# A change to a kernel

A Trainium2 kernel in Tile. Each change is traced through the code before it is run; then its result is given, and at the end why.

## The inputs

The reference program's inputs, by name, type and shape:

~~~text
x: float32 [32, 128, 64, 64]
L0_conv_weight: float32 [128, 128, 3, 3]
L0_conv_kd1: float32 [1, 6, 32, 2, 2, 2]
L0_conv_kd2: float32 [1, 6, 32, 2, 2, 2]
L0_conv_k11: float32 [1, 6, 32, 2, 2, 2]
L0_conv_k12: float32 [1, 6, 32, 2, 2, 2]
L0_conv_k21: float32 [1, 6, 32, 2, 2, 2]
L0_conv_k22: float32 [1, 6, 32, 2, 2, 2]
L1_attn_Wk: float32 [128, 128]
L1_attn_bk: float32 [128]
L1_attn_Wv: float32 [128, 128]
L1_attn_bv: float32 [128]
L1_ffn_router_w: float32 [128, 8]
L1_ffn_router_b: float32 [8]
L1_ffn_expert_w: float32 [8, 128, 128]
L1_ffn_expert_b: float32 [8, 128]
~~~

## The kernel

This version passes the check below. Parts that the changes do not touch are left out, as marked.

~~~python
import heapq
import math
from contextlib import ExitStack
import concourse.bass as bass
import concourse.tile as tile
from concourse import mybir
from concourse.masks import make_identity
from concourse._compat import with_exitstack
F32 = mybir.dt.float32
AF = mybir.ActivationFunctionType
ALU = mybir.AluOpType
AX = mybir.AxisListType
PSUM = bass.MemoryType.PSUM
P = 128
# ... lines 15 to 17 left out
NE = 8
BIG = 3.0e38
class Plan:
    def __init__(self, room, quick=False):
        self.room, self.ops, self.quick = dict(room), [], quick
    def add(self, engine, us, due, run, after=(), take=(), free=(), late=0.0):
        self.ops.append((engine, us, due, run, tuple(after), tuple(take), tuple(free), late))
        return len(self.ops) - 1
    def run(self):
        ops, room = self.ops, self.room
        left = [len(set(o[4])) for o in ops]
        then = [[] for _ in ops]
# ... lines 30 to 91 left out
):
    nc = tc.nc
    B = x.shape[0]
# ... lines 95 to 97 left out
    SCALE = 1.0 / math.sqrt(float(B))
# ... lines 99 to 101 left out
    xf = dram.tile([B, P, n, 2 * n], F32, name="xf")
# ... lines 103 to 127 left out
    with ExitStack() as ph1:
# ... lines 129 to 137 left out
        made, xs, zs, vs, tile_of = {}, {}, {}, {}, {}
        on_pe = []
        def add(key, engine, us, at, run, after=(), take=(), free=(), late=0.0):
            after = [made[k] for k in after if k in made]
            if engine == "PE":
                after += on_pe[-1:]
            made[key] = plan.add(engine, us, SLOT * at, run, after, take, free, late)
            if engine == "PE":
                on_pe.append(made[key])
        lo, hi = slice(0, n), slice(n, P)
        def twiddles(m):
            def run():
                t = tile_of["tw", m] = bp.tile([P, 6, 2, 2, 2, n // 2], F32, tag="tw", name=f"tw{m}")
                for ax in range(2):
                    nc.sync.dma_start(
                        t[ax * n : (ax + 1) * n].rearrange("p a i j c d -> p (a i j c d)"),
                        tw[m, ax].rearrange("a i j c d -> (a i j c d)").partition_broadcast(n),
                    )
            return run
        def unit(m, eng):
            def run():
                cur = tile_of["bf", m] = bp.tile([P, 2, n], F32, tag="bf", bufs=2, name=f"bf{m}_in")
                eng.tensor_tensor(cur[:, 0, :], ident[:, 0:n], ident[:, n : 2 * n], ALU.add)
                if m == 1:
                    eng.tensor_copy(
                        cur[lo, 0, :].rearrange("p (k r) -> p r k", r=2), ident[lo, 0:n].rearrange("p (r k) -> p r k", r=2)
                    )
                eng.memset(cur[:, 1, :], 0.0)
            return run
        def level(m, idx, eng):
            def run():
                s = 1 << (idx if m == 2 else 5 - idx)
                t, cur = tile_of["tw", m], tile_of["bf", m]
                nxt = tile_of["bf", m] = bp.tile([P, 2, n], F32, tag="bf", bufs=2, name=f"bf{m}_{idx}")
                pr = bp.tile([P, 2, 2, 2, n], F32, tag="bp", name=f"bp{m}_{idx}")
                for j in range(2):
                    xj = cur.rearrange("p x (d j s) -> p x d j s", j=2, s=s)[:, :, :, j]
                    for c in range(2):
                        for i in range(2):
                            ti = t[:, idx, i, j, c, :].rearrange("p (d s) -> p d s", s=s).unsqueeze(1)
                            eng.tensor_tensor(
                                pr[:, j, c].rearrange("p x (d i s) -> p x d i s", i=2, s=s)[:, :, :, i],
                                ti.to_broadcast([P, 2, n // (2 * s), s]), xj, ALU.mult,
# ... lines 181 to 226 left out
            def run():
                wr = tile_of["wr", k] = fp.tile([P, 2, 4, 4, 32], F32, tag="f", name=f"wr{k}")
                nc.gpsimd.memset(wr, 0.0)
                for q, starts in ((0, (0, 64)), (1, (192, 256)), (2, (128, 320))):
                    for m in range(2):
                        src = tile_of["wm"][:, :, starts[m] + 16 * k : starts[m] + 16 * k + 16]
                        for t in range(2):
                            nc.gpsimd.tensor_copy(
                                wr[:, t, m : m + 3 : 2, :, q : q + 7 : 3].rearrange("i m g p -> i p g m"),
                                src[:, :, 8 * t : 8 * t + 8].rearrange("i p (g m) -> i p g m", g=4),
                            )
            return run
        def rows_turned(k):
            def run():
                pt = tile_of["pwr", k] = pp.tile([P, 2, 512], F32, tag="ps", name=f"pwr{k}")
                wr = tile_of["wr", k].rearrange("i t m g r -> i (t m) (g r)")
                for j in range(8):
                    nc.tensor.transpose(pt.rearrange("r u c -> r (u c)")[:, j * P : (j + 1) * P], wr[:, j, :], ident)
            return run
        def rows_out(k):
            def run():
                nc.vector.tensor_copy(
                    wst[:, 8 * k : 8 * k + 8, :].rearrange("r t i -> r (t i)"), tile_of["pwr", k].rearrange("r u c -> r (u c)")
                )
            return run
        def load(b, k):
            def run():
                if k == 0:
                    xs[b] = xp.tile([P, NPIX], F32, tag="x", name=f"x{b}")
                nc.sync.dma_start(xs[b][:, k * 512 : (k + 1) * 512], xv[b][:, k * 512 : (k + 1) * 512])
            return run
        def stats(b, k):
            def run():
                if k == 0:
                    tile_of["bs", b] = st.tile([P, 8, 6], F32, name=f"gbs{b}", tag="gbs", bufs=2)
                for j in range(2 * k, 2 * k + 2):
                    nc.vector.bn_stats(tile_of["bs", b][:, j, :], xs[b][:, j * 512 : (j + 1) * 512])
            return run
        def group_norm(b):
# ... lines 266 to 270 left out
                v["ps"] = pp.tile([P, 2, 512], F32, tag="ps", name=f"gps{b}")
                nc.tensor.matmul(v["ps"][:, 0, 0:1], gmean, v["mv"][:, 0:1], start=True, stop=True)
            def spread():
                ms, mv = st.tile([P, 4], F32, name=f"gms{b}", tag="gms", bufs=2), v["mv"]
                v["ms"] = ms
                nc.vector.tensor_copy(ms[:, 0:1], v["ps"][:, 0, 0:1])
                nc.vector.tensor_sub(ms[:, 1:2], mv[:, 0:1], ms[:, 0:1])
                nc.vector.scalar_tensor_tensor(ms[:, 2:3], ms[:, 1:2], ms[:, 1:2], mv[:, 1:2], ALU.mult, ALU.add)
            def variances():
                nc.tensor.matmul(v["ps"][:, 0, 1:2], gmean, v["ms"][:, 2:3], start=True, stop=True)
            def shifted():
                nc.vector.tensor_scalar_add(v["ms"][:, 3:4], v["ps"][:, 0, 1:2], GN_EPS)
            def power():
                v["rstd"] = st.tile([P, 1], F32, name=f"grstd{b}", tag="grstd", bufs=2)
                nc.gpsimd.tensor_tensor(v["rstd"], v["ms"][:, 3:4], mhalf[:, 0:1], ALU.pow)
                if b < 4:
                    v["nmr"] = st.tile([P, 1], F32, name=f"gnmr{b}", tag="gnmr", bufs=2)
                    nc.gpsimd.tensor_tensor(v["nmr"], v["ms"][:, 0:1], v["rstd"], ALU.mult)
                    nc.gpsimd.tensor_scalar_mul(v["nmr"], v["nmr"], -1.0)
            def scaled(k):
                def run():
                    part = xs[b][:, k * 1024 : (k + 1) * 1024]
                    if b < 4:
                        nc.scalar.activation(part, part, AF.Identity, bias=v["nmr"], scale=v["rstd"])
                        return
                    nc.vector.tensor_scalar(part, part, v["ms"][:, 0:1], v["rstd"], ALU.subtract, ALU.mult)
                return run
            return moments, means, spread, variances, shifted, power, [scaled(k) for k in range(4)]
        def turn_over(b, g):
            def run():
                ps = tile_of["pz", b, g] = pp.tile([P, 2, 512], F32, tag="ps", name=f"pz{b}_{g}")
                pv = ps.rearrange("w u (k c) -> w (u k) c", c=P)
                for k in range(8):
                    h = 2 * (8 * g + k)
                    nc.tensor.transpose(pv[:, k, :], xs[b][:, h * n : (h + 2) * n], ident)
            return run
        def turned(b, g, r):
            def run():
                if g == 0 and r == 0:
                    zs[b] = zp.tile([P, n, n], F32, tag="z", name=f"z{b}")
                pv = tile_of["pz", b, g].rearrange("w u (k c) -> w (u k) c", c=P)
                for half in range(2):
                    nc.scalar.copy(
                        zs[b][half * n : (half + 1) * n, :, 32 * r + 8 * g : 32 * r + 8 * g + 8],
                        pv[r * n : (r + 1) * n, :, half * n : (half + 1) * n].rearrange("w h c -> w c h"),
                    )
            return run
        def along_w(b, g):
            def run():
                ps = tile_of["pv", b, g] = pp.tile([P, 2, 512], F32, tag="ps", name=f"pv{b}_{g}")
                for k in range(8):
                    for half in range(2):
                        rows = slice(half * n, (half + 1) * n)
                        for r in range(2):
                            nc.tensor.matmul(
                                ps[r * n : (r + 1) * n, half, k * n : (k + 1) * n],
                                zs[b][rows, 8 * g + k, :], pw[rows, r, :], start=True, stop=True,
                            )
            return run
        def w_out(b, g):
            def run():
                if g == 0:
                    vs[b] = vp.tile([P, n, P], F32, tag="v", name=f"v{b}")
                nc.scalar.copy(
                    vs[b].rearrange("h w (a c) -> h w a c", a=2)[:, :, :, 8 * g : 8 * g + 8],
                    tile_of.pop(("pv", b, g)).rearrange("h a (c w) -> h w a c", w=n),
                )
            return run
        def along_h(b, g):
            def run():
                ps = tile_of["pf", b, g] = pp.tile([P, 2, 512], F32, tag="ps", name=f"pf{b}_{g}")
                pl = ps.rearrange("c u m -> c (u m)")
                for j in range(8):
                    nc.tensor.matmul(
                        pl[:, j * P : (j + 1) * P], vs[b][:, 8 * g + j, :], ph.rearrange("h r m -> h (r m)"),
                        start=True, stop=True,
                    )
            return run
        def h_out(b, g):
            def run():
                f = tile_of["f", b, g] = fp.tile([P, 8, 2 * n], F32, tag="f", name=f"f{b}_{g}")
                copy = nc.scalar.copy if g % 4 == 3 else nc.vector.tensor_copy
                copy(f.rearrange("c w m -> c (w m)"), tile_of.pop(("pf", b, g)).rearrange("c u m -> c (u m)"))
            return run
        def store(b, g):
            def run():
                f = tile_of.pop(("f", b, g))
                for k in range(0, 8, 4):
                    nc.sync.dma_start(xf[b, :, 8 * g + k : 8 * g + k + 4, :], f[:, k : k + 4])
# ... lines 360 to 366 left out
        def norm(b):
# ... lines 368 to 373 left out
            for k in range(4):
                add(("bn", b, k), "DVE", 1.4, at + 0.02 * k, stats(b, k), [("x", b, 2 * k), ("x", b, 2 * k + 1), ("nm", b - 2, 3)])
        def norm_on_pe(b, step):
            if not 0 <= b < B:
                return
            at = b - 0.9
            if step == 0:
                gn = tile_of["gn", b] = group_norm(b)
                add(("ag", b), "DVE", 0.4, at, gn[0], [("bn", b, k) for k in range(4)])
                add(("g1", b), "PE", 0.3, at, gn[1], [("ag", b)], ("ps",))
                add(("gm", b), "DVE", 0.7, at, gn[2], [("g1", b)])
            else:
                gn = tile_of.pop(("gn", b))
                add(("g2", b), "PE", 0.3, at, gn[3], [("gm", b)])
                add(("gr", b), "DVE", 0.25, at, gn[4], [("g2", b)], (), ("ps",))
                add(("gp", b), "POOL", 0.6 if b >= 4 else 1.6, at, gn[5], [("gr", b)])
                for k in range(4):
                    add(("nm", b, k), *(("DVE", 0.85) if b >= 4 else ("ACT", 1.05)), at + 0.01 * k, gn[6][k], [("gp", b)])
        def piece(kind, b, g, at):
            if not 0 <= b < B:
                return
            if kind == "pz":
                add(
                    ("pz", b, g), "PE", 1.0, at, turn_over(b, g), [("nm", b, k) for k in range(4)],
# ... lines 398 to 405 left out
            elif kind == "pv":
                add(
                    ("pv", b, g), "PE", 1.12, at, along_w(b, g),
                    [("zo", b, k, r) for k in range(4) for r in range(2)] + ["wi"], ("ps",),
                )
                add(
                    ("vo", b, g), "ACT", 1.02, at, w_out(b, g),
                    [("pv", b, g)] + [("pf", b - 2, k) for k in range(8)] + ([("vo", b, 0)] if g else []), (), ("ps",),
                )
            else:
                add(("pf", b, g), "PE", 1.95, at, along_h(b, g), [("vo", b, k) for k in range(8)], ("ps",))
                on_act = g % 4 == 3
                add(("fo", b, g), "ACT" if on_act else "DVE", 1.02 if on_act else 1.22, at, h_out(b, g), [("pf", b, g)], ("f",), ("ps",))
                add(("fs", b, g), "SP", 0.9, at, store(b, g), [("fo", b, g)], (), ("f",), 5.0)
        butterfly(1, "DVE", nc.vector, -0.5, 1.9)
        add("wi", "DVE", 1.2, -0.4, input_matrices, [("b1", 5)])
# ... lines 422 to 425 left out
        for s in range(B + 2):
            if s + 2 < B:
# ... lines 428 to 445 left out
            if s == 6:
                add("wr", "PE", 0.6, 6.0, weight_rows, [("b0", 5), "sel"], ("ps",))
                add("wd", "DVE", 0.8, 6.0, weight_matrices, ["wr"], (), ("ps",))
                butterfly(2, "POOL", nc.gpsimd, 7.0, 4.5)
                add("wo", "DVE", 1.2, 9.0, output_matrices, [("b2", 5)])
                add("wm", "SP", 0.5, 10.0, weight_taps, [("b2", 5)], (), (), 4.0)
            if 12 <= s < 16:
                k = s - 12
                add(("wr", k), "POOL", 5.0, s - 0.5, onto_rows(k), ["wm", ("pf", s - 3, 4)], ("f",))
                add(("wt", k), "PE", 1.1, s, rows_turned(k), [("wr", k)], ("ps",))
                add(("we", k), "DVE", 1.25, s, rows_out(k), [("wt", k)], (), ("ps", "f"))
        with tc.manual_schedule():
            plan.run()
    with ExitStack() as ph2:
# ... lines 460 to 466 left out
        NB = B // 4
        outs = [op.tile([P, n, n], F32, name=f"o{half}") for half in range(2)]
        plan = Plan({"l": 8, "s": 2, "c": 2, "f": 2, "g": 4, "m": 2, "o": 4})
        made, tile_of = {}, {}
        def add(key, engine, us, at, run, after=(), take=(), free=(), late=0.0):
            made[key] = plan.add(engine, us, at, run, [made[k] for k in after if k in made], take, free, late)
        def load(w, j):
            t = tile_of["l", w, j] = lp.tile([P, NB, 2, n], F32, tag="l", name=f"l{w}_{j}")
# ... lines 475 to 479 left out
        def spread(w, j, k):
            if j == 0 and k == 0:
                tile_of["s", w] = sp.tile([P, n, 3, B], F32, tag="s", name=f"s{w}")
# ... lines 483 to 492 left out
        def taps(w):
            c = tile_of["c", w] = cf.tile([P, n, 2], F32, tag="c", name=f"c{w}")
            a = tile_of.pop(("a", w))
            nc.gpsimd.tensor_tensor(c[:, :, 0], a[:, 0, 0, :], a[:, 1, 1, :], ALU.add)
            nc.gpsimd.tensor_tensor(c[:, :, 1], a[:, 1, 0, :], a[:, 0, 1, :], ALU.subtract)
        def weights(w, half, t):
            if t == 0:
                tile_of["f", w, half] = wf.tile([P, n, 2, n], F32, tag="f", name=f"f{w}_{half}")
            c = tile_of["c", w]
            pg = [gp.tile([P, 2, 512], F32, tag="g", name=f"g{w}_{half}_{t}_{k}") for k in range(2)]
# ... lines 503 to 512 left out
        def weights_out(w, half, t, k):
            o = 16 * t + 8 * k
            f = tile_of["f", w, half].rearrange("i h k o -> i (h k) o")[:, :, o : o + 8]
            copy = nc.vector.tensor_copy if k else nc.scalar.copy
            copy(f.rearrange("i m (g o) -> i m g o", g=2), tile_of["g", w, half, t][k].rearrange("i g (o m) -> i m g o", o=4))
        def mix(w, half, g, k):
            if k == 0:
                tile_of["m", w, half, g] = mp.tile([P, 16, n], F32, tag="m", name=f"m{w}_{half}_{g}")
            ps, s, f = tile_of["m", w, half, g], tile_of["s", w], tile_of["f", w, half]
            for q in range(8 * k, 8 * k + 8):
                for r in range(2):
                    for hh in range(2):
                        h = 32 * hh + 16 * g + q
                        nc.tensor.matmul(
                            ps[hh * n : (hh + 1) * n, q, :],
                            s[:, h].rearrange("i k b -> i (k b)")[:, B * r : B * r + n],
# ... lines 529 to 531 left out
        def mix_out(w, half, g, hh):
            h = 32 * hh + 16 * g
            copy = nc.vector.tensor_copy if hh else nc.scalar.copy
            copy(
# ... lines 536 to 544 left out
        def mixing(w, half, t, at):
# ... lines 546 to 548 left out
            add(
                ("m", w, half, t), "PE", 2.08, at, lambda: mix(w, half, g, k),
# ... lines 551 to 557 left out
            for hh in range(2):
                add(
                    ("mo", w, half, g, hh), "DVE" if hh else "ACT", 1.25 if hh else 1.05, at,
# ... lines 561 to 569 left out
        for w in range(n):
# ... lines 571 to 579 left out
            for half in range(2):
                for t in range(4):
# ... lines 582 to 584 left out
                    add(
                        ("g", w, half, t), "PE", 1.17, at, lambda w=w, half=half, t=t: weights(w, half, t),
# ... lines 587 to 589 left out
                    for k in range(2):
                        add(
                            ("go", w, half, t, k), "DVE" if k else "ACT", 1.25 if k else 1.05, at,
# ... lines 593 to 600 left out
    cps = ctx.enter_context(tc.tile_pool(name="cps", bufs=1, space=PSUM))
# ... lines 602 to 604 left out
    rp = ctx.enter_context(tc.tile_pool(name="rp", bufs=10))
    st = ctx.enter_context(tc.tile_pool(name="st", bufs=1))
    up = ctx.enter_context(tc.tile_pool(name="up", bufs=1))
    wp = ctx.enter_context(tc.tile_pool(name="wp", bufs=2))
# ... lines 609 to 616 left out
    bv_sb = ct.tile([1, P], F32, name="bv_sb")
    nc.scalar.dma_start(bv_sb, bv.unsqueeze(0))
    rb_sb = ct.tile([P, NE], F32, name="rb_sb")
    nc.scalar.dma_start(rb_sb, router_b.partition_broadcast(P))
    ew_sb = ct.tile([P, NE, P], F32, name="ew_sb")
    nc.scalar.dma_start(ew_sb, expert_w.rearrange("e d c -> d e c"))
    rank = ct.tile([P, NE], F32, name="rank")
    for e in range(NE):
        nc.gpsimd.memset(rank[:, e : e + 1], float(NE - e))
    ntok = ct.tile([1, 1], F32, name="ntok")
    nc.gpsimd.memset(ntok, float(NPIX))
    ones = ct.tile([P, P], F32, name="ones")
    nc.gpsimd.memset(ones, 1.0)
    NG = 4
    xg = [ct.tile([P, 4, P + 1], F32, name=f"xg{i}") for i in range(NG)]
    for t in xg:
        nc.gpsimd.memset(t[:, :, P : P + 1], 1.0)
    QX = P + 2 * NE
    prx = [ct.tile([P, QX], F32, name=f"prx{i}") for i in range(2)]
    for t in prx:
        nc.scalar.dma_start(t[:, P + NE : QX], router_w)
    rws = ct.tile([P, NE], F32, name="rws")
    tk = [ct.tile([P, NT, P], F32, name=f"tk{i}") for i in range(2)]
    u = up.tile([P, n, P], F32, name="u")
    with tc.tile_pool(name="prep", bufs=1) as prep:
        ebb = prep.tile([P, NE, P], F32, name="ebb")
        nc.scalar.dma_start(
            ebb.rearrange("p e c -> p (e c)"), expert_b.rearrange("e c -> (e c)").partition_broadcast(P)
        )
        om = prep.tile([P, P], F32, name="om")
        nc.gpsimd.memset(om, 1.0 / P)
        for half in range(2):
            es = slice(4 * half, 4 * half + 4)
            pe = eps.tile([P, 512], F32, tag="pe", name=f"pm{half}")
            nc.tensor.matmul(pe, om, ew_sb[:, es, :].rearrange("d e c -> d (e c)"), start=True, stop=True)
            nc.vector.scalar_tensor_tensor(
                ebb[:, es, :].rearrange("p e c -> p (e c)"), ebb[:, es, :].rearrange("p e c -> p (e c)"),
                1.0 / P, pe, ALU.mult, ALU.subtract,
            )
        nc.vector.tensor_add(ew_sb, ew_sb, ebb)
        pe = eps.tile([P, 512], F32, tag="pe", name="pms")
        nc.tensor.matmul(pe[:, 0:NE], ones, prx[0][:, P + NE : QX], start=True, stop=True)
        nc.vector.tensor_copy(rws, pe[:, 0:NE])
    plan = Plan({"cv": 1, "pe": 3, "tl": 3, "r": 10, "x": 2, "xg": NG, "xn": 2, "xT": 2, "tm": 2, "so": 2, "gate": 2})
    SLOT = 114.0
    SHIFT = {
        "ad": 0.75, "at": -0.21, "f": 0.63, "gt": 0.63, "h": -0.15, "ho": -1.5, "l": 0.63, "lg": 0.15,
        "m": -0.08, "na": -0.08, "pe": 0.49, "pg": -0.45, "pt": -0.03, "pwa": -0.08, "pwb": 0.15,
        "r": -0.33, "s": 0.1, "sa": 0.33, "so": -0.09, "st": 0.47, "to": 0.52, "va": -0.08, "vb": 0.15,
        "wo": 0.12, "x": 0.44, "xT": 0.44, "xg": 0.12, "xn": 0.35,
    }
    made = {}
    def add(b, key, engine, us, at, run, after=(), take=(), free=(), late=0.0):
        names = [k if isinstance(k, tuple) else (b, k) for k in after]
        at += SHIFT.get(key.rstrip("0123456789_"), 0.0)
        made[b, key] = plan.add(
            engine, us, SLOT * at, run, [made[k] for k in names if k[0] >= 0], take, free, late
        )
    xs, rs, tile_of = {}, {}, {}
    def transfers(b):
        def load_x():
            xs[b] = xp.tile([P, HW, HW], F32, tag="x", name=f"y{b}")
            nc.sync.dma_start(xs[b].rearrange("c h w -> c (h w)"), xv[b])
        def load_r(e):
            def run():
                t = rs[b, e] = rp.tile([P, 16 * n], F32, tag="r", name=f"r{b}_{e}")
                for r in range(2):
                    nc.sync.dma_start(t[r * n : (r + 1) * n], pfv[b, e, r])
            return run
        for e in range(8):
            add(b, f"r{e}", "SP", 0.2, b - 0.5 + 0.08 * e, load_r(e), take=("r",), late=5.0)
        add(b, "x", "SP", 0.1, b + 0.2, load_x, take=("x",), late=12.0)
    def conv(b):
        def w_inverse(e):
            def run():
                ps = tile_of["cv", b, e] = cps.tile([P, 8, P], F32, tag="cv", name=f"pu{b}_{e}")
                for k in range(8):
                    nc.tensor.matmul(
                        ps[:, k, :], rs[b, e][:, k * P : (k + 1) * P], qw.rearrange("w r m -> w (r m)"),
# ... lines 696 to 706 stand in the diff
            return run
        def h_inverse(g):
            def run():
                ps = tile_of["cy", b, g] = cps.tile([P, 16 * n], F32, tag="cv", name=f"py{b}_{g}")
                for k in range(16):
                    for oh in range(2):
                        rows = slice(oh * n, (oh + 1) * n)
                        nc.tensor.matmul(
                            ps[rows, k * n : (k + 1) * n], u[:, 16 * g + k, rows], hm, start=True, stop=True
                        )
            return run
        def h_out(g):
            def run():
                acc = xs[b][:, :, 16 * g : 16 * g + 16]
                nc.vector.tensor_tensor(
                    acc, tile_of.pop(("cy", b, g)).rearrange("o (w h) -> o h w", h=n), acc, ALU.add
                )
            return run
        for e in range(8):
            at = b + 0.08 * e
# ... lines 727 to 733 stand in the diff
            at = b + 0.68 + 0.07 * g
            add(b, f"h{g}", "PE", 2.15, at, h_inverse(g), [f"wo{e}_{oh}" for e in range(8) for oh in range(2)], ("cv",))
            add(b, f"ho{g}", "DVE", 1.25, at, h_out(g), [f"h{g}", "x"], (), ("cv",))
    def front(b):
        t = tk[b % 2]
        v = {}
        def bn(bs, lo, hi):
            for i in range(lo, hi):
                nc.vector.bn_stats(bs[:, i].rearrange("p a s -> p (a s)"), t[:, i, :])
        def moments(which):
            bs = v["bs"]
            even, odd = bs[:, :, 0, :], bs[:, :, 1, :]
            m2 = st.tile([P, 5, NT], F32, name=f"m2{which}_{b}", tag=f"m2{which}", bufs=2)
            total, diff, var, nmr, rstd = (m2[:, k, :] for k in range(5))
            nc.vector.tensor_add(total, even[:, :, 1], odd[:, :, 1])
            nc.vector.tensor_sub(diff, even[:, :, 1], odd[:, :, 1])
            nc.vector.tensor_add(var, even[:, :, 2], odd[:, :, 2])
            nc.vector.tensor_mul(diff, diff, diff)
            nc.vector.tensor_scalar(var, var, 1.0 / P, LN_EPS, ALU.mult, ALU.add)
            nc.vector.scalar_tensor_tensor(var, diff, 0.25, var, ALU.mult, ALU.add)
            v[which] = total, var, nmr, rstd
        def power(which):
            total, var, nmr, rstd = v[which]
            nc.gpsimd.tensor_tensor(rstd, var, mhalf, ALU.pow)
        def turn(g):
            def run():
                ps = tile_of["pt", b, g] = tps.tile([P, 512], F32, tag="tl", name=f"pt{b}_{g}")
                x1 = xs[b].rearrange("c h w -> c (h w)")
                for k in range(4):
                    i = 4 * g + k
                    nc.tensor.transpose(ps[:, k * P : (k + 1) * P], x1[:, i * P : (i + 1) * P], ident)
            return run
        def turned(g):
            def run():
                nc.scalar.copy(
                    t[:, 4 * g : 4 * g + 4, :].rearrange("p k c -> p (k c)"), tile_of.pop(("pt", b, g))
                )
            return run
        def stats1(g):
            def run():
                if g == 0:
                    v["bs"] = st.tile([P, NT, 2, 3], F32, name=f"bs1_{b}", tag="bs", bufs=2)
                bn(v["bs"], 4 * g, 4 * g + 4)
            return run
        s1 = b + 1
        for g in range(8):
            at = s1 + 0.016 * g
            add(b, f"pt{g}", "PE", 0.55, at, turn(g), [(b - 2, f"st{g}")] + [f"ho{k}" for k in range(4)], ("tl",))
            add(b, f"to{g}", "ACT", 0.6, at, turned(g), [f"pt{g}"], (), ("tl",))
            add(b, f"sa{g}", "DVE", 1.15, at, stats1(g), [f"to{g}"] + (["sa0"] if g else []))
        add(b, "va", "DVE", 1.9, s1 + 0.14, lambda: moments(1), [f"sa{g}" for g in range(8)])
        add(b, "pwa", "POOL", 5.6, s1 + 0.14, lambda: power(1), ["va"])
        def nmr1():
            total, var, nmr, rstd = v[1]
            nc.vector.scalar_tensor_tensor(nmr, total, -0.5, rstd, ALU.mult, ALU.mult)
        add(b, "na", "DVE", 0.9, s1 + 0.14, nmr1, ["pwa"])
        def norm(g):
            def run():
                total, var, nmr, rstd = v[1]
                for k in range(4):
                    i = 4 * g + k
                    nc.scalar.activation(
                        xg[g % NG][:, k, 0:P], t[:, i, :], AF.Identity, bias=nmr[:, i : i + 1], scale=rstd[:, i : i + 1]
                    )
            return run
        def gram(g):
            def run():
                if g == 0:
                    v["pg"] = tps.tile([P, 512], F32, tag="tl", name=f"pg{b}")
                for k in range(4):
                    i = 4 * g + k
                    nc.tensor.matmul(
                        v["pg"][:, 0 : P + 1], xg[g % NG][:, k, 0:P], xg[g % NG][:, k, :],
                        start=(i == 0), stop=(i == NT - 1),
                    )
            return run
        for g in range(8):
            at = s1 + 0.26 + 0.016 * g
            add(b, f"xg{g}", "ACT", 1.7, at, norm(g), ["na", (b if g >= NG else b - 1, f"pg{(g - NG) % 8}")], ("xg",))
            add(b, f"pg{g}", "PE", 1.06, at, gram(g), [f"xg{g}"] + ([f"pg{g - 1}"] if g else []), ("tl",) if g == 0 else (), ("xg",))
# ... lines 814 to 857 left out
        at = s1 + 0.40
        add(b, "gs", "DVE", 0.3, at, gsum, ["pg7"], (), ("tl",))
        add(b, "pa", "PE", 0.9, at, rows_mm, ["gs"], ("tl",))
        add(b, "rows", "DVE", 0.42, at, rows_out, ["pa"], (), ("tl",))
        add(b, "pb", "PE", 0.7, at, kv1, ["rows"], ("tl",))
        add(b, "t1", "DVE", 0.3, at, kv1_out, ["pb"])
        add(b, "pb2", "PE", 0.7, at, kv2, ["t1"])
        add(b, "sm", "DVE", 0.5, at, soft1, ["pb2"])
        add(b, "pr", "ACT", 0.4, at, soft2, ["sm"], (), ("tl",))
        add(b, "sr", "DVE", 0.3, at, soft3, ["pr"])
        add(b, "sn", "ACT", 0.4, at, soft4, ["sr"])
        add(b, "pc", "PE", 0.5, at, attn, ["sn"], ("tl",))
        add(b, "prx", "DVE", 0.3, at, attn_out, ["pc", (b - 2, "pp30")], (), ("tl",))
        def product(lo, m):
            def run():
                x1 = xs[b].rearrange("c h w -> c (h w)")
                ps = tile_of["pp", b, lo] = tps.tile([P, 512], F32, tag="tl", name=f"pp{b}_{lo}")
                for k in range(m):
                    i = lo + k
                    nc.tensor.matmul(
                        ps[:, k * QX : (k + 1) * QX], x1[:, i * P : (i + 1) * P], prx[b % 2], start=True, stop=True
                    )
            return run
        def scaled(lo, m):
            def run():
                total, var, nmr, rstd = v[1]
                ps = tile_of["pp", b, lo]
                if lo == 0:
                    v["lq"] = st.tile([P, NT, 2, NE], F32, name=f"lq{b}", tag="lq")
                for k in range(m):
                    i = lo + k
                    nc.scalar.activation(
                        ps[:, k * QX : k * QX + P], ps[:, k * QX : k * QX + P], AF.Identity,
                        bias=nmr[:, i : i + 1], scale=rstd[:, i : i + 1],
                    )
                nc.scalar.copy(
                    v["lq"][:, lo : lo + m].rearrange("p k r e -> p k (r e)"),
                    ps[:, 0 : m * QX].rearrange("p (k q) -> p k q", q=QX)[:, :, P:QX],
                )
            return run
        def added(lo, m):
            def run():
                if lo == 0:
                    v["bs"] = st.tile([P, NT, 2, 3], F32, name=f"bs2_{b}", tag="bs", bufs=2)
                ps = tile_of.pop(("pp", b, lo))[:, 0 : m * QX].rearrange("p (k q) -> p k q", q=QX)
                nc.vector.tensor_tensor(t[:, lo : lo + m, :], ps[:, :, 0:P], t[:, lo : lo + m, :], ALU.add)
                bn(v["bs"], lo, lo + m)
            return run
        for j, lo in enumerate(range(0, NT, 3)):
            m = min(3, NT - lo)
            at = s1 + 0.45 + 0.016 * j
            add(b, f"pp{lo}", "PE", 0.3 * m, at, product(lo, m), ["prx", (b - 1, "lg")], ("tl",), ("x",) if lo == 30 else ())
# ... lines 910 to 913 left out
            add(
                b, f"ad{lo}", "DVE", 0.54 * m, at, added(lo, m),
                [f"at{lo}"] + (["ad0"] if lo else [f"pg{g}" for g in range(8)]), (), ("tl",),
            )
        def row(name, bufs=1):
# ... lines 919 to 923 left out
        def logits1():
# ... lines 925 to 927 left out
            nc.vector.scalar_tensor_tensor(nmr, v[2][0], -0.5, nmr, ALU.mult, ALU.add)
            nc.vector.tensor_tensor(lg, lq[:, :, 0, :], by_expert(rstd), ALU.mult)
            nc.vector.tensor_add(lg, lg, lq[:, :, 1, :])
            nc.vector.tensor_tensor(eq, by_expert(nmr), by_token(rws), ALU.mult)
            nc.vector.tensor_add(lg, lg, eq)
        def nmr2():
            total, var, nmr, rstd = v[2]
            nc.vector.scalar_tensor_tensor(nmr, total, -0.5, rstd, ALU.mult, ALU.mult)
            nc.vector.tensor_scalar_add(nmr, nmr, 1.0)
            tile_of["norm", b] = rstd, nmr
        def first_max(k):
            m, f, oh = v["tops"][:, 2 * k, :], v["tops"][:, 2 * k + 1, :], v["oh"][k]
            nc.vector.tensor_reduce(m, v["lg"], AX.X, ALU.max)
            nc.vector.tensor_tensor(v["eq"], v["lg"], by_expert(m), ALU.is_equal)
            nc.vector.tensor_tensor(v["eq"], v["eq"], by_token(rank), ALU.mult)
            nc.vector.tensor_reduce(f, v["eq"], AX.X, ALU.max)
            nc.vector.tensor_tensor(oh, v["eq"], by_expert(f), ALU.is_equal)
        def logits2():
            nc.vector.tensor_tensor(v["lg"], v["lg"], by_expert(v[2][3]), ALU.mult)
            nc.vector.tensor_tensor(v["lg"], v["lg"], by_token(rb_sb), ALU.add)
            v["tops"] = st.tile([P, 6, NT], F32, name=f"tops{b}", tag="tops")
            v["oh"] = row("oh1", 2), row("oh2")
        def second():
            nc.vector.scalar_tensor_tensor(v["lg"], v["oh"][0], -BIG, v["lg"], ALU.mult, ALU.add)
        def between():
            g2 = v["tops"][:, 5, :]
            nc.vector.tensor_sub(g2, v["tops"][:, 2, :], v["tops"][:, 0, :])
        def exponent():
            g2 = v["tops"][:, 5, :]
            nc.scalar.activation(g2, g2, AF.Exp)
        def gates():
            g1, g2 = v["tops"][:, 4, :], v["tops"][:, 5, :]
            oh1, oh2 = v["oh"]
            nc.vector.tensor_scalar_add(g1, g2, 1.0)
            nc.vector.reciprocal(g1, g1)
            nc.vector.tensor_tensor(oh2, oh2, by_expert(g2), ALU.mult)
            nc.vector.tensor_add(oh1, oh1, oh2)
            nc.vector.tensor_tensor(oh1, oh1, by_expert(g1), ALU.mult)
            tile_of["gate", b] = oh1
        at = s1 + 0.64
        add(b, "vb", "DVE", 1.9, at, lambda: moments(2), [f"ad{lo}" for lo in range(0, NT, 3)])
        add(b, "pwb", "POOL", 5.6, at, lambda: power(2), ["vb"])
        add(b, "lg", "DVE", 2.8, at, logits1, ["vb"])
        add(b, "nb", "DVE", 1.0, at + 0.1, nmr2, ["pwb", "lg"])
        add(b, "l2", "DVE", 1.8, at + 0.1, logits2, ["nb"], ("gate",))
        add(b, "f1", "DVE", 2.6, at + 0.1, lambda: first_max(0), ["l2"])
        add(b, "f2", "DVE", 0.5, at + 0.1, second, ["f1"])
        add(b, "f3", "DVE", 2.6, at + 0.1, lambda: first_max(1), ["f2"])
        add(b, "f4", "DVE", 0.3, at + 0.1, between, ["f3"])
        add(b, "f5", "ACT", 0.3, at + 0.1, exponent, ["f4"])
        add(b, "gt", "DVE", 3.2, at + 0.1, gates, ["f5"])
    def experts(b):
        t = tk[b % 2]
        def normal(g):
            def run():
                rstd, nmr = tile_of["norm", b]
                x = tile_of["xn", b, g] = wp.tile([P, 4, P], F32, tag="xn", name=f"xn{b}_{g}")
                for k in range(4):
                    i = 4 * g + k
                    nc.scalar.activation(
                        x[:, k, :], t[:, i, :], AF.Identity, bias=nmr[:, i : i + 1], scale=rstd[:, i : i + 1]
                    )
            return run
        def turn(g):
            def run():
                x = tile_of.pop(("xn", b, g))
                ps = tile_of["px", b, g] = tps.tile([P, 512], F32, tag="tl", name=f"px{b}_{g}")
                for k in range(4):
                    nc.tensor.transpose(ps[:, k * P : (k + 1) * P], x[:, k, :], ident)
            return run
        def turned(g):
            def run():
                x = tile_of["xT", b, g] = wp.tile([P, 4, P], F32, tag="xT", name=f"xT{b}_{g}")
                nc.scalar.copy(x.rearrange("p k c -> p (k c)"), tile_of.pop(("px", b, g)))
            return run
        def expert(i, half):
            def run():
                es = slice(4 * half, 4 * half + 4)
                ps = tile_of["pe", b, i, half] = eps.tile([P, 512], F32, tag="pe", name=f"pe{b}_{i}_{half}")
                nc.tensor.matmul(
                    ps, tile_of["xT", b, i // 4][:, i % 4, :], ew_sb[:, es, :].rearrange("d e c -> d (e c)"),
                    start=True, stop=True,
                )
            return run
        def gated(i, half):
            def run():
                es = slice(4 * half, 4 * half + 4)
                if i % 2 == 0 and half == 0:
                    tile_of["tm", b, i // 2] = wp.tile([P, 2, NE, P], F32, tag="tm", name=f"tm{b}_{i}")
                nc.vector.tensor_tensor(
                    tile_of["tm", b, i // 2][:, i % 2, es, :],
                    tile_of.pop(("pe", b, i, half)).rearrange("p (e c) -> p e c", c=P),
# ... lines 1020 to 1025 stand in the diff
                for k in range(2):
                    nc.gpsimd.tensor_tensor(tm[:, k, 0:4, :], tm[:, k, 0:4, :], tm[:, k, 4:8, :], ALU.add)
                nc.gpsimd.tensor_tensor(tm[:, :, 0:2, :], tm[:, :, 0:2, :], tm[:, :, 2:4, :], ALU.add)
                for m in range(2):
                    nc.gpsimd.tensor_tensor(t[:, lo : lo + 2, :], t[:, lo : lo + 2, :], tm[:, :, m, :], ALU.add)
            return run
        def back(g):
            def run():
                ps = tile_of["po", b, g] = tps.tile([P, 512], F32, tag="tl", name=f"po{b}_{g}")
                for k in range(4):
                    nc.tensor.transpose(ps[:, k * P : (k + 1) * P], t[:, 4 * g + k, :], ident)
            return run
        def store(g):
            def run():
                so = wp.tile([P, 512], F32, tag="so", name=f"so{b}_{g}")
                nc.scalar.copy(so, tile_of.pop(("po", b, g)))
                nc.sync.dma_start(ov[b][:, g * 512 : (g + 1) * 512], so)
            return run
        s2 = b + 2
        for g in range(8):
            at = s2 + 0.125 * g
            add(b, f"xn{g}", "ACT", 1.7, at - 0.1, normal(g), ["nb"], ("xn",))
            add(b, f"px{g}", "PE", 0.55, at - 0.05, turn(g), [f"xn{g}"], ("tl", "xT"), ("xn",))
            add(b, f"xT{g}", "ACT", 0.6, at - 0.05, turned(g), [f"px{g}"], (), ("tl",))
            for k in range(4):
                i = 4 * g + k
                for half in range(2):
                    add(
                        b, f"pe{i}_{half}", "PE", 0.86, at + 0.125 * (2 * k + half) / 8, expert(i, half), [f"xT{g}"],
# ... lines 1055 to 1065 stand in the diff
                    )
            add(b, f"st{g}", "PE", 0.55, at + 0.25, back(g), [f"s{2 * g}", f"s{2 * g + 1}"], ("tl",))
            add(b, f"so{g}", "ACT", 0.6, at + 0.25, store(g), [f"st{g}"], (), ("tl",))
    for b in range(B):
        transfers(b)
        conv(b)
        front(b)
        experts(b)
    with tc.manual_schedule():
        plan.run()
def arrange(inputs):
    import numpy as np
    x = {k: np.asarray(v) for k, v in inputs.items()}
    w = x["L0_conv_weight"].transpose(1, 2, 3, 0)
    conv_w = np.concatenate([w[:, :, 0], w[:, :, 2, :64], w[:, :, 1], w[:, :, 2, 64:]], axis=-1)
    tw = np.stack(
        [
            np.stack([x["L0_conv_" + name][0].transpose(0, 2, 3, 4, 1) for name in pair])
            for pair in (("kd1", "kd2"), ("k11", "k12"), ("k21", "k22"))
        ]
    )
    got = {
        "x": x["x"],
        "conv_w": conv_w,
        "tw": tw,
        "wkT": x["L1_attn_Wk"].T,
        "bk": x["L1_attn_bk"],
        "wvT": x["L1_attn_Wv"].T,
        "bv": x["L1_attn_bv"],
        "router_w": x["L1_ffn_router_w"],
        "router_b": x["L1_ffn_router_b"],
        "expert_w": x["L1_ffn_expert_w"],
        "expert_b": x["L1_ffn_expert_b"],
    }
    return {f"in_{k}_dram": np.ascontiguousarray(v) for k, v in got.items()}
def build(arrays):
    import concourse.bacc as bacc
    nc = bacc.Bacc("TRN2", target_bir_lowering=False, num_devices=1)
    args = [
        nc.dram_tensor(k, a.shape, mybir.dt.from_np(a.dtype), kind="ExternalInput").ap() for k, a in arrays.items()
    ]
    shape = arrays["in_x_dram"].shape
    args.append(nc.dram_tensor("out_0_dram", shape, F32, kind="ExternalOutput").ap())
    with tile.TileContext(nc) as tc:
        kernel_body(tc, *args)
    return nc
def kernel(**inputs):
    from concourse.bass_utils import run_bass_kernel_spmd
    arrays = arrange(inputs)
    r = run_bass_kernel_spmd(build(arrays), [arrays], core_ids=[0])
    return r.results[0]["out_0_dram"]
~~~

## The check

Each version is built for the chip and then run in the instruction-level simulator with its race detector on. The run must end, and the outputs must be finite and agree with the reference within bounds. A version can fail by a data race, a semaphore race, a deadlock, NaN or inf, wrong values, a read of memory that it has not written, or a refusal by the build. The simulator fills memory that was never written with NaN and refuses most reads of bytes that still belong to an earlier tile. Tile gives a tile its slot at its first write; tiles of one tag take their slots in the order in which the code first writes them, while other ready work may be reordered; a deadlock over slots is found when the kernel is built.

## Change 1, to the kernel above

~~~diff
--- before.py
+++ after.py
@@ -696,11 +696,14 @@
                         start=True, stop=True,
                     )
             return run
-        def w_out(e, oh):
+        shared = b < 2
+        def w_out(e, k):
             def run():
                 ps = tile_of["cv", b, e]
-                for r in range(2):
-                    nc.scalar.copy(
+                for j in range(2):
+                    r, oh = (k, j) if shared else (j, k)
+                    copy = nc.vector.tensor_copy if shared and k else nc.scalar.copy
+                    copy(
                         u[r * n : (r + 1) * n, :, oh * n + 8 * e : oh * n + 8 * e + 8],
                         ps[oh * n : (oh + 1) * n, :, r * n : (r + 1) * n].rearrange("h o w -> h w o"),
                     )
@@ -727,7 +730,7 @@
             add(b, f"w{e}", "PE", 1.8, at, w_inverse(e), [f"r{e}"] + [(b - 1, f"h{k}") for k in range(4)], ("cv",), ("r",))
             for oh in range(2):
                 add(
-                    b, f"wo{e}_{oh}", "ACT", 1.2, at, w_out(e, oh),
+                    b, f"wo{e}_{oh}", *(("DVE", 1.4) if shared and oh else ("ACT", 1.2)), at, w_out(e, oh),
                     [f"w{e}"] + [(b - 1, f"h{k}") for k in range(4)], (), ("cv",) if oh else (),
                 )
         for g in range(4):
@@ -1020,6 +1023,16 @@
                     tile_of["gate", b][:, i, es].unsqueeze(2).to_broadcast([P, 4, P]), ALU.mult,
                 )
             return run
+        def weighed(i, half):
+            def run():
+                ps = tile_of.pop(("pe", b, i, half))
+                for e in range(4):
+                    nc.vector.scalar_tensor_tensor(
+                        t[:, i, :], ps[:, e * P : (e + 1) * P], tile_of["gate", b][:, i, 4 * half + e : 4 * half + e + 1],
+                        t[:, i, :], ALU.mult, ALU.add,
+                    )
+            return run
+        direct = ()
         def summed(j):
             def run():
                 tm, lo = tile_of.pop(("tm", b, j)), 2 * j
@@ -1055,11 +1068,15 @@
                         ("pe",), ("xT",) if k == 3 and half else (),
                     )
                     add(
-                        b, f"m{i}_{half}", "DVE", 0.7, at + 0.125 * (2 * k + half) / 8, gated(i, half),
-                        [f"pe{i}_{half}", "gt"] + ([f"m{i - k % 2}_0"] if k % 2 or half else []), ("tm",) if k % 2 == 0 and half == 0 else (),
+                        b, f"m{i}_{half}", "DVE", 1.2 if i // 2 in direct else 0.7, at + 0.125 * (2 * k + half) / 8,
+                        weighed(i, half) if i // 2 in direct else gated(i, half),
+                        [f"pe{i}_{half}", "gt"] + ([f"m{i - k % 2}_0"] if k % 2 or half else []),
+                        ("tm",) if k % 2 == 0 and half == 0 and i // 2 not in direct else (),
                         ("pe",) + (("gate",) if i == NT - 1 and half else ()),
                     )
-                if k % 2:
+                if k % 2 and i // 2 in direct:
+                    made[b, f"s{i // 2}"] = made[b, f"m{i}_1"]
+                elif k % 2:
                     add(
                         b, f"s{i // 2}", "POOL", 5.45, at + 0.125 * (2 * k + 2) / 8, summed(i // 2),
                         [f"m{i - 1 + a}_{h}" for a in range(2) for h in range(2)], (), ("tm",),
~~~

### Trace

**Step 1. Hunks in order.**
- Hunk 1 (`w_out` in `conv`): adds `shared = b < 2`. The second index becomes `k`, with `r, oh = (k, j) if shared else (j, k)`. The `k == 1` half of batches 0 and 1 moves to VectorE. It touches PSUM tag `cv` and SBUF tile `u`.
- Hunk 2: plan entry `wo{e}_{oh}` gets engine "DVE", 1.4 when `shared and oh`. The `free` of `("cv",)` stays on entry 1.
- Hunk 3 (`experts`): adds `weighed` and `direct = ()`.
- Hunk 4: the `m` entries choose between `weighed` and `gated`; `s` may alias `m{i}_1`.

**Step 2. Hunks 3 and 4.** `direct` is an empty tuple, so `i // 2 in direct` is False for every i. For i = 0, 15 and 31 the cost is 0.7, the function is `gated(i, half)`, and the take is `("tm",)` exactly when `k % 2 == 0 and half == 0`. The branch `elif k % 2:` is the old `if k % 2:`. `weighed` is defined and never called. `direct` is bound in `experts(b)` before the loop that tests it. These two hunks emit what was emitted before.

**Step 3. Coverage of `u`.** For b = 0, k = 0 gives (r, oh) = (0,0), (0,1), and k = 1 gives (1,0), (1,1). For b = 2, k = 0 gives (0,0), (1,0), and k = 1 gives (0,1), (1,1). All four pairs are written either way. For e = 0 the columns are `oh*64 + 0..7`, for e = 4 `oh*64 + 32..39`, and for e = 7 `oh*64 + 56..63`. Across the eight e all 128 columns of both partition halves are filled. Each `h{g}` lists all sixteen `wo{e}_{oh}` names, which are unchanged, so values and written bytes are complete.

**Step 4. Legality on VectorE.** The source `ps[oh*64:(oh+1)*64, :, 64:128]`, turned to "h w o", is [64, 64, 8]; the destination `u[64:128, :, oh*64+8e : +8]` is [64, 64, 8]. Both are F32, with one PSUM input and an SBUF output. For j = 0 the input starts at partition 0 and the output at 64. The Trainium skill's account of held Vector instructions tracks input and output start quadrants separately, and its hang condition needs two SBUF tensor inputs; this copy has none. The operands are legal.

**Step 5. Can ACT and DVE collide in PSUM?** The `cv` tile is 8 × 128 × 4 = 4096 bytes, two banks. ACT reads columns 0..63 of every block, DVE columns 64..127: same banks, same quadrants, with no plan edge between `wo{e}_0` and `wo{e}_1`. The Trainium skill's PSUM page says ScalarE reads against VectorE reads in one bank and quadrant do collide, so the danger is real. Tile, however, serializes any same-bank pair of two engines within a tensor, and both entries read one tile, `tile_of["cv", b, e]`. The second in program order receives a wait, so the plan's overlap is lost in time but the accesses are ordered.

**Step 6. Writes to `u`.** In shared batches ACT writes partitions 0..63 and DVE 64..127, so they are disjoint. Batch 1 must not overwrite while batch 0 is read: `[(b - 1, f"h{k}") for k in range(4)]` remains on each `wo`, and Tile adds the semaphore from PE's reads to each writer. Batch 2's ACT writes come after batch 1's `h` entries by the same list. The new writer adds no unordered access.

**Step 7. Early release of the planned `cv` room.** The room is 1, and `free` belongs to `wo{e}_1` alone. Previously both entries were on ACT. Now DVE may finish `wo{e}_1` while ACT is still occupied, and the plan may then emit `w{e+1}` before `wo{e}_0`. Is data lost? No: the key ("cv", b, e) is distinct per e and not popped, and a tile's release depends on all its accessors, so `w{e+1}` must wait for `wo{e}_0`. What remains is a possible deadlock over the slot.

**Step 8. Can the inversion arise in batch 0?** Slot 0 holds no front or expert work on ACT. When `w0` ends, ACT starts `wo0_0` (1.2) and DVE `wo0_1` (1.4) at about the same moment. Both are emitted before `w1` can take the room. The same holds for e = 3 and e = 6. After e = 7 the next taker is `h0`, which depends on every `wo`.

**Step 9. Batch 1.** Front(0) shares ACT. The `to` entries last 0.6, shorter than DVE's 1.4, so a single one does not invert. The `xg` entries last 1.7 and are due at 1 + 0.26 + 0.12 + 0.016g = 1.38..1.49; `wo{e}` is due at 1 + 0.08e + 0.12, which is 1.52 for e = 5 and 1.60 for e = 6. So `xg` would outrank `wo5_0` or `wo6_0` if both were ready.

A cycle would need this order: `w{e+1}`, then a `pg` on PE, then an `xg4..7` waiting for that `pg`, then `wo{e}_0` on ACT. PE would stand at `w{e+1}` for the slot, and ACT at `xg` for PE.

**Step 10. Do those times meet?** Count from the end of batch 0's `h3`. Each w round costs about 1.8 + 1.4 = 3.2, so `w6` ends near 6 × 3.2 + 1.8 = 21. For `xg`, eight `sa` cost 9.2, interleaved with `wo` on DVE; then `va` 1.9, `pwa` 5.6 and `na` 0.9, with a few units of `ho`, `pt` and `to` before. That puts `xg0` near 21 to 25. `wo6_0` is therefore likely picked just before `xg0`, but the margin is small. At e = 7 the hazard vanishes, since `h0` waits for all `wo`. The selection rule lies in the left-out lines of `Plan.run`, so the inversion is not proved.

**Step 11. A bare inversion without the cycle.** If only `w{e+1}` precedes `wo{e}_0`, ACT's copy needs just `w{e}` and, by step 5, DVE's `wo{e}_1`, both already issued, and releases the slot. Whether manual scheduling accepts that order cannot be read from the printed lines.

**Step 12. Python details.** `*((...) if ... else (...))` supplies engine and time as positionals, followed by `at` and the function: `add` gets its arguments in order. `shared` is local to each `conv(b)` call, so the delayed `run` closures see their own batch.

**Step 13. Weighing.** Values, coverage, legality and ordering close. The riskiest new access is the DVE read of `cv` beside ACT's read of the same banks, closed by Tile's same-bank ordering on the one tile `tile_of["cv", b, e]`. The leftover risk is a slot deadlock in batch 1 from the room freed by `wo{e}_1` alone; it needs an unlucky plan order that the estimate places just out of reach. A pass is expected, with D as the main alternative.

Verdict before the run: it passes the check (chance of passing: 68 in 100).

### Result

The version deadlocked.

~~~text
DeadlockException: Deadlock detected!
Tile pu1_7_47017 (needed by I-47018, InstMatmult from kernel.py::694) is waiting for a slot of tag 'cv' of pool 'cps' (bufs=1); all of that tag's slots are held by pu1_6_46994.
Tile r3_1_47035 (needed by I-47036, InstDMACopy from kernel.py::684) is waiting for a slot of tag 'r' of pool 'rp' (bufs=10); all of that tag's slots are held by r1_7_46634, r2_0_46650, r2_1_46666, r2_2_46844, r2_3_46892, r2_4_46923, r2_5_46947, r2_6_46971, r2_7_46987, r3_0_47008.
If the tiles on a line above must be live at the same time, raise bufs= for their tag or give some of them another tag.
  line 1132, in kernel: r = run_bass_kernel_spmd(build(arrays), [arrays], core_ids=[0])
  line 1126, in build: with tile.TileContext(nc) as tc:
~~~

## Trying a fix

Step 7 found this. Batch 1's `pu1_7`, allocated by `w7`, needs the only `cv` slot, still held by `pu1_6`: `wo6_1` gave the room back before `wo6_0` was issued. The line on `r3_1` follows, as `r1_7` waits for `w7`. `w{e}` must follow `wo{e-1}_0` too.

~~~diff
--- before.py
+++ after.py
@@ -728,5 +728,8 @@
         for e in range(8):
             at = b + 0.08 * e
-            add(b, f"w{e}", "PE", 1.8, at, w_inverse(e), [f"r{e}"] + [(b - 1, f"h{k}") for k in range(4)], ("cv",), ("r",))
+            add(
+                b, f"w{e}", "PE", 1.8, at, w_inverse(e),
+                [f"r{e}"] + [(b - 1, f"h{k}") for k in range(4)] + ([f"wo{e - 1}_0"] if e else []), ("cv",), ("r",),
+            )
             for oh in range(2):
                 add(
~~~

The room still comes back with `wo{e-1}_1`, and the new edge adds `wo{e-1}_0`, so both readers of `pu1_6` are issued before `pu1_7` is first written. The key exists, because the loop adds it one pass earlier, and `h0` already waits for all sixteen copies. No tile or byte is added. The split between the two engines stays. The remaining risk is a shifted plan order that exposes another slot inversion, which seems small. Chance of passing: 90 in 100.

The patched version passed the check.

The pass confirms that the edge to `wo{e - 1}_0` is enough; the patched version was not run on a chip. It does not show whether an ACT entry stood in the way of `wo6_0`, or which. The patch cures the fault and keeps the split over the two engines. It gives up planning `w{e}` ahead of the ACT copy, and adds the edge in unshared batches too. Were `direct` filled, the alias `made[b, f"m{i}_1"]` would leave `m{i-1}_1` and `m{i}_0` uncovered in the plan.

## Why change 1 failed

A slot is free only when every reader of its tile is done, so the next taker must not be planned ahead of a reader that is still to come if that reader's engine may first have to wait for work behind the taker. `("cv",) if oh else ()` returns the planner's room after one reader alone, and no edge held `w{e+1}` back for the other. Before the change both readers were ACT entries planned side by side on one queue, which likely kept the other reader ahead of the next taker. The messages name no ACT entry, and the lines of `Plan.run` that choose the order are left out. If an ACT entry closed a cycle, it was likely an `xg` of batch 0 waiting for a `pg`.

On a chip. The build stops while the instructions are being ordered, so no program exists and nothing reaches a chip.

The trace in hindsight. Steps 7 and 9 found the mechanism. Step 10 then dismissed it by estimated times, "likely picked just before `xg0`", and step 13 called it "just out of reach". The failure came at e = 6, a round weighed there.

The estimate counted each w round as 1.8 + 1.4 with no wait on DVE, though the same step has the `sa` entries interleaved with `wo` there, and it relied on a margin that it called small. The printed code needed no times to show the gap: `w{e+1}` listed `r`, the `h` entries of the batch before and the room, none of which covered `wo{e}_0`. The patched version adds that one edge and passes.

Step 9's priorities leave their order unchanged by `SHIFT`, with `"wo": 0.12` and `"xg": 0.12` both added; those sums stand. Step 11 left open whether the bare inversion alone is accepted, and the run does not settle it.

To carry over. When the readers of a tile in a one-slot tag are split over two engines, check that the planner's room is returned only after both, or that the next taker depends on both; an estimate of durations does not close that gap.
